# A change to a kernel

A Trainium2 kernel in Tile. Each change is traced through the code before it is run; then its result is given, and at the end why.

## The inputs

From the reference program:

~~~python
kernel_name = 'mk_seq_preln_d2_jaxref_r4_9938b0'
~~~

The reference program's inputs, by name, type and shape:

~~~text
L0_attn_x: float32 [4, 1024, 256]
L0_attn_W_qkv: float32 [256, 768]
L0_attn_W_out: float32 [256, 256]
L0_ffn_gate_w: float32 [256, 8]
L0_ffn_gate_b: float32 [8]
L0_ffn_rw1: float32 [8, 256, 512]
L0_ffn_rb1: float32 [8, 512]
L0_ffn_rw2: float32 [8, 256, 512]
L0_ffn_rb2: float32 [8, 512]
L0_ffn_rw3: float32 [8, 512, 256]
L0_ffn_rb3: float32 [8, 256]
L0_ffn_sw1: float32 [2, 256, 512]
L0_ffn_sb1: float32 [2, 512]
L0_ffn_sw2: float32 [2, 256, 512]
L0_ffn_sb2: float32 [2, 512]
L0_ffn_sw3: float32 [2, 512, 256]
L0_ffn_sb3: float32 [2, 256]
L1_attn_wq: float32 [256, 256]
L1_attn_bq: float32 [256]
L1_attn_wk: float32 [256, 256]
L1_attn_bk: float32 [256]
L1_attn_wv: float32 [256, 256]
L1_attn_bv: float32 [256]
L1_attn_wo: float32 [256, 256]
L1_attn_bo: float32 [256]
L1_attn_gamma: float32 [256]
L1_attn_beta: float32 [256]
L1_ffn_gate_w: float32 [256, 8]
L1_ffn_experts: float32 [8, 256, 256]
~~~

## The kernel

This version passes the check below. Parts that the changes do not touch are left out, as marked.

~~~python
from contextlib import ExitStack
import concourse.bass as bass
import concourse.tile as tile
from concourse import mybir
from concourse._compat import with_exitstack
from concourse.masks import make_identity
F32 = mybir.dt.float32
F32R = mybir.dt.float32r
BF16 = mybir.dt.bfloat16
I32 = mybir.dt.int32
U32 = mybir.dt.uint32
AF = mybir.ActivationFunctionType
ALU = mybir.AluOpType
AX = mybir.AxisListType
PSUM = bass.MemoryType.PSUM
P = 128
D = 256
NB = 4
S = 1024
NT = NB * S // P
UT = 4
UN = UT * P
NU = NT // UT
H = 16
DH = 16
WIN = 64
E = 8
FF = 512
NF = FF // P
CAP = S // E
# ... lines 31 to 67 left out
):
    nc = tc.nc
    mm = nc.tensor.matmul
# ... lines 71 to 80 left out
    def mm_on(*args, **kw):
        return on_tensor(nc.tensor.matmul, *args, **kw)
    def turn_on(*args, **kw):
        return on_tensor(nc.tensor.transpose, *args, **kw)
    const = ctx.enter_context(tc.tile_pool(name="const", bufs=1))
    small = ctx.enter_context(tc.tile_pool(name="small", bufs=3))
    work = ctx.enter_context(tc.tile_pool(name="work", bufs=3))
    banks = ctx.enter_context(ExitStack())
    sets = {}
    def open_banks(**sizes):
        banks.close()
        sets.clear()
        for name, n in sizes.items():
            sets[name] = banks.enter_context(
                tc.tile_pool(name=f"ps_{name}", bufs=n, space=PSUM)
            )
    def open_pairs():
        open_banks(two=3, acc=1, misc=1)
    def two_banks():
        return sets["two"].tile([P, 1024], F32, tag="two", name="two")
# ... lines 101 to 106 left out
        two = two_banks()
# ... lines 108 to 112 left out
    open_banks(one=7, acc=1)
    def one_bank():
        if "one" in sets:
            return lone_bank("one")
        turns.append(0)
        return acc_bank() if len(turns) % 2 else misc_bank()
    turns = []
    x_rows = x_in.rearrange("b s d -> (b s) d")
    out_rows = out.rearrange("b s d -> (b s) d")
    x_t = []
# ... lines 123 to 126 left out
    ident = const.tile([P, P], F32, tag="ident", name="ident")
# ... lines 128 to 137 left out
        base=-DH,
        pattern=[[-32, 4], [0, 32]],
        channel_multiplier=1,
    )
    minus_row = const.tile([P, 1], F32, tag="minus_row", name="minus_row")
    nc.vector.tensor_reduce(minus_row, dsel, AX.X, ALU.max, negate=True)
# ... lines 144 to 150 left out
    first_w.append(first_pool.tile([P, NF, D], F32, name="first2"))
# ... lines 152 to 173 left out
        for kc in range(2):
# ... lines 175 to 180 left out
        for kc in range(2):
# ... lines 182 to 191 left out
        rows = slice(0, 32 * len(tokens))
# ... lines 193 to 195 left out
        rows = slice(0, 32 * n)
# ... lines 197 to 260 left out
    with ExitStack() as lc:
        wpool = lc.enter_context(tc.tile_pool(name="a0_w", bufs=1))
        pool = lc.enter_context(tc.tile_pool(name="a0", bufs=2))
        ST = S // P
        LAG = 2
# ... lines 266 to 270 left out
        with tc.tile_pool(name="a0_raw", bufs=1) as rpool:
# ... lines 272 to 318 left out
        for n, row in enumerate((minus_row, first_row)):
# ... lines 320 to 486 left out
        def weigh(i: int):
# ... lines 488 to 514 left out
            for ab in range(2):
                heads = pt[:, 2 * ab : 2 * ab + 2].rearrange("p r g o c -> p (r g) o c")
                for h in range(2):
                    rows = slice(WIN * h, WIN * h + WIN)
                    for o in range(2):
                        part = heads[rows, :, o]
                        if o == h:
                            nc.gpsimd.affine_select(
                                out=part, in_=part, compare_op=ALU.is_ge, fill=0.0,
                                base=0, pattern=[[0, 8], [1, WIN]], channel_multiplier=-1,
# ... lines 525 to 527 left out
                        else:
                            nc.gpsimd.affine_select(
                                out=part, in_=part, compare_op=ALU.is_ge, fill=0.0,
                                base=-1, pattern=[[0, 8], [-1, WIN]], channel_multiplier=1,
# ... lines 532 to 573 left out
        AHEAD = 3
        EARLY = NT - UT - 4
        job, middle, late = [], [], []
# ... lines 577 to 596 left out
        def end_ffn():
# ... lines 598 to 600 left out
            unit = shared_steps(E, first_w, 0, glu, lambda f: glu[:, f, :])
# ... lines 602 to 623 left out
        for _ in project(0):
# ... lines 625 to 639 left out
        for i in range(NT + LAG + 2):
            last, m = i - LAG, i + AHEAD
# ... lines 642 to 660 left out
            if middle:
                next(middle[0])
                late.append(middle.pop())
            if AHEAD <= m - 1 < NT:
# ... lines 665 to 671 left out
            if 0 <= last < NT:
                sums(last, pts.pop(last), oT_ps)
                oTs[last] = work.tile([P, 512], F32, tag="oT", name="oT0", bufs=2)
                nc.scalar.copy(oTs[last], oT_ps)
        for _ in early_job:
            pass
        in_turn.clear()
        open_pairs()
    def paced(ins, other):
        tc.add_manual_dep(
            ins,
            other.name,
            mybir.DependencyInfo(mybir.DependencyClass.Sync, mybir.DependencyReason.DATA),
            reason="pace",
        )
# ... lines 687 to 696 stand in the diff
    expert_no_i = fpool.tile([P, E], I32, name="expert_no_i")
# ... lines 698 to 720 stand in the diff
    ffn0 = ExitStack()
    with ExitStack() as lc:
        wpool = ffn0.enter_context(tc.tile_pool(name="f0_w", bufs=1))
        spool = ffn0.enter_context(tc.tile_pool(name="f0_s", bufs=1))
        pool = ffn0.enter_context(tc.tile_pool(name="f0", bufs=2))
        f0pool = pool
# ... lines 727 to 743 left out
        for k in range(2):
            t = pool.tile([P, D], F32, tag="yr0", name="sb3_k", bufs=7)
# ... lines 746 to 752 left out
        nc.gpsimd.iota(down_i, pattern=[[-1, E]], base=E, channel_multiplier=0)
# ... lines 754 to 757 left out
        nc.gpsimd.affine_select(
            out=before_m, in_=before_m, compare_op=ALU.is_ge, fill=0.0,
            base=-1, pattern=[[1, P]], channel_multiplier=-1,
# ... lines 761 to 764 left out
        nc.gpsimd.iota(full_i, pattern=[[P, NT]], base=0, channel_multiplier=0)
# ... lines 766 to 780 left out
        def choose():
            def t2(name):
                return small.tile([P, NT, 1], F32, tag=f"{name}_g", name=name)
# ... lines 784 to 814 left out
        def shared(e: int, weights, u: int):
            glu = f0pool.tile([P, NF, UN], F32, tag="glu", name="glu")
            return shared_steps(
                e, weights, u, glu,
                lambda f: f0pool.tile([P, UN], F32, tag="act", name="act", bufs=3),
# ... lines 820 to 841 left out
        for _ in range(2):
            for done in shared(E, first_w, next(first_units)):
                keep(done, 1)
        ps = one_bank()
# ... lines 846 to 869 left out
        tiles = wpool.tile([P, 2, E], F32, name="tiles")
# ... lines 871 to 948 left out
        for job in todo:
# ... lines 950 to 1001 left out
        def up(xbT, ws, nt: int, n: int):
# ... lines 1003 to 1005 left out
            for f0 in range(0, NF, fs):
# ... lines 1007 to 1018 left out
                for ff in range(fs):
                    f = f0 + ff
                    act = pool.tile([P, BT], F32, tag="act", name="act_b", bufs=3)
                    nc.scalar.activation(
# ... lines 1023 to 1025 left out
                        bias=b_blk[0][:, f, n : n + 1],
# ... lines 1027 to 1062 left out
        last = None
        for m, (t0, nt, n) in enumerate(order):
            ws, b3_t, _ = ahead
# ... lines 1066 to 1072 left out
            last = glu, ws[2], b3_t, t0, nt
# ... lines 1074 to 1079 left out
    def wait(n: int):
        for _ in range(n):
            yield 0
    def gate_steps(i0: int, i1: int, bank, lag: int):
        std = small.tile([P, NT], F32, tag="std", name="std")
        nc.scalar.activation(std[:, i0:i1], mv_all[:, i0:i1, 1], AF.Sqrt, bias=eps_t)
        yield from wait(lag)
        nc.vector.reciprocal(rstd_all[:, i0:i1], std[:, i0:i1])
        yield from wait(lag)
# ... lines 1089 to 1101 left out
        yield from wait(2 * lag)
        xTs = []
        for j in range(0, i1 - i0, 2):
            pair = xns[j : j + 2]
            ps = bank()
            for h, xn in enumerate(pair):
                for kc in range(2):
                    c = (2 * h + kc) * P
                    turn_on(ps[:, c : c + P], xn[:, kc * P : (kc + 1) * P], ident)
            xT = gpool.tile([P, 4, P], F32, tag="xTg", name="xTg")
            n = 2 * len(pair)
            nc.scalar.copy(xT[:, :n, :].rearrange("p k t -> p (k t)"), ps[:, : n * P])
            xTs += [xT[:, 2 * h : 2 * h + 2, :] for h in range(len(pair))]
            yield 1
        yield from wait(lag)
        across = gates_across(bank(), gw1, [lambda kc, xT=xT: xT[:, kc, :] for xT in xTs])
        yield 1
        yield from wait(lag)
        nc.vector.tensor_scalar(
            gates[:, i0:i1, :],
            gates_down(bank(), across, i1 - i0),
            CLIP,
            None,
            ALU.max,
# ... lines 1126 to 1213 stand in the diff
        top_v = pool.tile([P, 4, 8], F32, tag="top_v", name="top_v", bufs=1)
        top_i = pool.tile([P, 4, 8], U32, tag="top_i", name="top_i", bufs=1)
        top_f = pool.tile([P, 4, 8], F32, tag="top_f", name="top_f", bufs=1)
        rounds = CAP // 8
        def of_round(k: int):
            return slice(32 * (k // 4), 32 * (k // 4) + 32), k % 4
        last = []
        def behind(do, *args, **kw):
            with ExitStack() as order:
                for ins in last:
                    order.enter_context(tc.issue_after(ins))
                last[:] = [do(*args, **kw).ins]
        for k in range(rounds):
            q, a = of_round(k)
            behind(nc.vector.max, out=top_v[q, a, :], in_=cur[q, a, :])
            yield 0
            if k + 1 < rounds:
                q1, a1 = of_round(k + 1)
                behind(
                    nc.vector.match_replace,
                    out=cur[q1, a1, :], in_to_replace=top_v[q, a, :], in_values=cur[q, a, :],
                    imm_value=-1.0,
                )
                yield 0
            if (k + 1) % (rounds // parts):
                continue
            part = (k + 1) * parts // rounds - 1
            rows = slice(part * P // parts, (part + 1) * P // parts)
            for a in range(4):
                behind(
                    nc.vector.max_index,
                    out=top_i[rows, a, :], in_max=top_v[rows, a, :], in_values=cur[rows, a, :],
                )
# ... lines 1247 to 1253 stand in the diff
                    for h in range(parts):
                        row = 64 * h + 32 * (j % 2) if parts == 2 else 32 * j
# ... lines 1256 to 1271 stand in the diff
            chosen[g, part] = slot_gate, slot_tok, slot_row
            after()
            yield 1
# ... lines 1275 to 1281 stand in the diff
                in_=xn_d[b][:, :],
                in_offset=bass.IndirectOffsetOnAxis(ap=slots[2][:, n : n + 1], axis=0),
            )
            xgs.append(xg)
        newest["rows"] = ga.ins
        return xgs
    def turned(xgs, pool):
        ps = one_bank()
        for h, xg in enumerate(xgs):
            for kc in range(2):
                c = (2 * h + kc) * P
                nc.tensor.transpose(ps[:, c : c + P], xg[:, kc * P : (kc + 1) * P], ident)
# ... lines 1294 to 1301 stand in the diff
                for kc in range(2):
                    mm(
                        ps[:, h * D : (h + 1) * D],
                        lhsT=xgT[:, 2 * h + kc, :],
                        rhs=w_all[:, (2 * m + h) % E, kc, :],
                        start=(kc == 0),
                        stop=(kc == 1),
                    )
            for h in range(2):
                b, e = divmod(2 * m + h, E)
                yg = pool.tile([P, D], F32, tag="yg", name="yg", bufs=4)
                nc.scalar.activation(
# ... lines 1314 to 1327 stand in the diff
            if part:
                order.enter_context(tc.issue_after(newest["ranks"]))
            xgT = turned(xgs, pool)
        ps = two_banks()
        for c in range(2):
            for kc in range(2):
                for h in range(2):
                    half = slice(64 * h, 64 * h + 64)
# ... lines 1336 to 1403 stand in the diff
        apool = lc.enter_context(tc.tile_pool(name="a1_e", bufs=2, side="right"))
        dram = lc.enter_context(tc.tile_pool(name="a1_d", bufs=2, space=bass.MemoryType.DRAM))
        HN = S // H
        HU = UN // HN
        NP = NT
# ... lines 1409 to 1413 left out
        for n, w in enumerate((wq, wk)):
# ... lines 1415 to 1417 left out
            nc.vector.tensor_scalar(
                w_t.rearrange("p k (d c) -> p k d c", c=H),
                w_raw.rearrange("p k (c d) -> p k d c", d=DH),
                1.0 if n else DH**-0.5, None, ALU.mult,
# ... lines 1422 to 1424 left out
        for n, b in enumerate((bq, bk)):
# ... lines 1426 to 1429 left out
        ps = one_bank()
# ... lines 1431 to 1440 left out
        HR = 4 * DH
# ... lines 1442 to 1457 left out
        newest = {}
        def project(u: int):
            xnT = normed[u] = apool.tile([P, 2, UN], F32, tag="xnT", name="xnT_a1", bufs=1)
            for jp in range(UT // 2):
# ... lines 1462 to 1469 left out
                yield from wait(3)
# ... lines 1471 to 1481 left out
            for n, w_t in enumerate(wqk_t):
# ... lines 1483 to 1493 left out
                for g in range(2):
                    bias = b_col[:, 2 * n + g : 2 * n + g + 1]
# ... lines 1496 to 1535 left out
        def load(p: int):
            u, i = divmod(p, UT)
            q_st, k_st = q_ring[p % RING].bitcast(F32), k_ring[p % RING].bitcast(F32)
            for hh in range(2):
# ... lines 1540 to 1542 left out
                for m in range(2):
                    row = HR * hh + 2 * DH * m
# ... lines 1545 to 1549 left out
        def maxima(p: int, j: int, kk: int, tops):
            q_st, k_st = q_ring[p % RING], k_ring[p % RING]
            if "one" in sets and kk:
                whole, sc = [], bank_pair()
            else:
                two = two_banks().rearrange("p (h c) -> p h c", h=2)
                whole, sc = [two], [two[:, 0], two[:, 1]]
            for hh in range(2):
                rows = slice(HR * hh, HR * hh + HR)
# ... lines 1559 to 1565 left out
            if whole:
                last = nc.vector.tensor_reduce(tops[:, :, j, kk], whole[0], AX.X, ALU.max)
            else:
                for hh in range(2):
                    last = nc.vector.tensor_reduce(
# ... lines 1571 to 1595 left out
        def scores(p: int, k: int, rp: int):
            q_st, k_st = q_ring[p % RING], k_ring[p % RING]
            sc = bank_pair()
            cols = slice(rp * 512, (rp + 1) * 512)
            for top in range(2):
                for hh in range(2):
                    rows = slice(HR * hh, HR * hh + HR)
# ... lines 1603 to 1667 left out
        def finish(i0: int, ys):
            n = len(ys)
            lag = 2 if i0 + n < NT else 0
            mv = small.tile([P, 4, 2], F32, tag="mv1", name="mv1")
            for j in range(n):
                st = small.tile([P, 6], F32, tag="st", name="st")
# ... lines 1674 to 1676 left out
            yield from wait(lag)
            std = small.tile([P, 4], F32, tag="std1", name="std1")
            nc.scalar.activation(std[:, :n], mv[:, :n, 1], AF.Sqrt, bias=eps_t)
            yield from wait(lag)
            rstd = small.tile([P, 4], F32, tag="rstd1", name="rstd1")
            nc.vector.reciprocal(rstd[:, :n], std[:, :n])
            yield from wait(lag)
            for j in range(n):
                x = x_t[i0 + j]
                v = nc.gpsimd if lag else nc.vector
                v.tensor_scalar(
                    ys[j], ys[j], mv[:, j, 0:1], rstd[:, j : j + 1], ALU.subtract, ALU.mult
                )
                v.tensor_tensor(ys[j], ys[j], gamma_b, ALU.mult)
                v.tensor_tensor(ys[j], ys[j], beta_b, ALU.add)
                v.tensor_tensor(x, x, ys[j], ALU.add)
                yield from wait(lag)
            yield from wait(2 * lag)
            for j in range(n):
                note(i0 + j)
# ... lines 1697 to 1733 stand in the diff
        def step(jobs) -> int:
            while jobs:
                did = next(jobs[0], None)
                if did is not None:
                    return did
                jobs.pop(0)
            return 0
        def some(idle: bool):
            with ExitStack() as behind:
                for ins in newest.values():
                    behind.enter_context(tc.issue_after(ins))
                step(between)
                step(aside)
                if step(outs) or step(projects) or step(gating) or idle:
                    step(sort)
        def all_of(jobs):
            while jobs:
                step(jobs)
        top_parts, noted = {}, []
        def maxima_step(m: int, kk: int):
            p, j = divmod(m, KT)
            if p >= NP:
                return
            if j == 0 and kk == 0:
                top_parts[p] = small.tile([P, 2, KT, 2], F32, tag="tops", name="tops")
            maxima(p, j, kk, top_parts[p])
            if j == KT - 1 and kk == 1:
                if "one" in sets:
                    noted.append(p)
                else:
                    max_rows(p, top_parts.pop(p))
# ... lines 1765 to 1771 stand in the diff
                in_=ys_d[:, :],
                in_offset=bass.IndirectOffsetOnAxis(ap=slots[k][:, i : i + 1], axis=0),
            )
            if behind is not None:
                paced(ga.ins, behind)
            landing.append((i, k, yr))
        def take(lag: int):
            while len(landing) > lag:
                i, k, yr = landing.pop(0)
                nc.vector.scalar_tensor_tensor(
                    x_t[i], yr, weight[k][:, i, :], x_t[i], ALU.mult, ALU.add
# ... lines 1783 to 1789 left out
        def fetches():
            note_some()
            yield 0
            for i, k in to_fetch:
                fetch(i, k, newest["scalar"])
                yield from wait(2)
                take(2)
                note_some()
            yield from wait(4)
# ... lines 1799 to 1834 left out
        for _ in beside:
            pass
        ffn0.close()
        gpool = fc.enter_context(tc.tile_pool(name="f1", bufs=2))
# ... lines 1839 to 1849 left out
        for _ in values(0):
# ... lines 1851 to 1855 left out
        aside.append(fetches())
        before, oT_ps = None, None
        open_banks(one=5, two=1, acc=1)
        in_turn.append("all")
        for s in range(NP * KT + 1):
            p, k = divmod(s, KT)
            if k == 0:
# ... lines 1863 to 1866 left out
                if p + 3 < NP:
                    load(p + 3)
                if p % UT == 3 and p + 5 < NP:
# ... lines 1870 to 1875 left out
            noted.clear()
            for half in range(2 if p < NP else 0):
                pts.append(scores(p, k, half))
                maxima_step(s + AHEAD, half)
            for half in range(2 if s else 0):
                sums(*divmod(s - 1, KT), half, before, oT_ps)
# ... lines 1882 to 1888 stand in the diff
                nc.scalar.copy(
                    oT.rearrange("p g h n -> p h g n"),
                    oT_ps.rearrange("p (h g n) -> p h g n", h=2, g=4),
                )
                outs.append(put_out(p - 1, oT))
        in_turn.clear()
        open_pairs()
        all_of(outs)
        while between or gating or sort or aside:
            for jobs in (between, gating, sort, aside):
                step(jobs)
    with ExitStack() as lc:
        wpool = lc.enter_context(tc.tile_pool(name="f2_w", bufs=1))
        pool = lc.enter_context(tc.tile_pool(name="f2", bufs=2))
        w_all = wide[:, :4].rearrange("p u k t -> p (u k t)").rearrange(
            "p (e k f) -> p e k f", e=E, k=2
        )
        nc.sync.dma_start(out=w_all, in_=experts.rearrange("e (k p) f -> p e k f", p=P))
        place_i = wide[:, 4].rearrange("p k t -> p (k t)").bitcast(I32)
        paced(
            nc.gpsimd.iota(place_i, pattern=[[1, S]], base=0, channel_multiplier=0).ins, last_xn[0]
# ... lines 1910 to 2017 stand in the diff
    "L0_ffn_rw1", "L0_ffn_rb1", "L0_ffn_rw2", "L0_ffn_rb2", "L0_ffn_rw3", "L0_ffn_rb3",
    "L0_ffn_sw1", "L0_ffn_sb1", "L0_ffn_sw2", "L0_ffn_sb2", "L0_ffn_sw3", "L0_ffn_sb3",
    "L1_attn_wq", "L1_attn_bq", "L1_attn_wk", "L1_attn_bk", "L1_attn_wv", "L1_attn_bv",
    "L1_attn_wo", "L1_attn_bo", "L1_attn_gamma", "L1_attn_beta",
    "L1_ffn_gate_w", "L1_ffn_experts",
]
_OUTS = [((NB, S, D), "float32")]
def kernel(**inputs):
# ... lines 2026 to 2028 left out
    from concourse import mybir as _mybir
    from concourse.bass_utils import run_bass_kernel_spmd as _run
    nc = _bacc.Bacc("TRN2", target_bir_lowering=False, num_devices=1)
    arrays, args = {}, []
    for name in _INS:
        a = _np.ascontiguousarray(inputs[name])
        arrays[f"in_{name}_dram"] = a
        args.append(nc.dram_tensor(f"in_{name}_dram", a.shape, _mybir.dt.from_np(a.dtype), kind="ExternalInput").ap())
    for i, (shape, dtype) in enumerate(_OUTS):
        dt = _mybir.dt.from_np(_np.dtype(dtype))
        args.append(nc.dram_tensor(f"out_{i}_dram", shape, dt, kind="ExternalOutput").ap())
# ... lines 2040 to 2044 left out
~~~

## The check

Each version is built for the chip and then run in the instruction-level simulator with its race detector on. The run must end, and the outputs must be finite and agree with the reference within bounds. A version can fail by a data race, a semaphore race, a deadlock, NaN or inf, wrong values, a read of memory that it has not written, or a refusal by the build. The simulator fills memory that was never written with NaN and refuses most reads of bytes that still belong to an earlier tile. Tile gives a tile its slot at its first write; tiles of one tag take their slots in the order in which the code first writes them, while other ready work may be reordered; a deadlock over slots is found when the kernel is built. The race detector takes semaphore waits and drains, with what follows from them, as order. Queue order serves between TensorE's matmuls and transposes, except in the row-tile case below; on another engine it does not order a compute instruction's write after an earlier compute instruction's read, whatever the distance. It also counts as data races, when nothing orders them, two engines on one PSUM bank and 32-partition quadrant, reads included; two matmuls from different row tiles of one tiling mode into one bank and quadrant; and two Pool instructions in which different Q7 cores both read or both write the same 16 partitions, the cores being counted from each operand's start partition. A wait on an engine's compute instruction covers its earlier compute instructions. Most reads of SBUF or PSUM bytes last written under another tensor's name are refused, padding included.

## Change 1, to the kernel above

~~~diff
--- before.py
+++ after.py
@@ -687,10 +687,8 @@
     fc = ctx.enter_context(ExitStack())
     fpool = fc.enter_context(tc.tile_pool(name="f1_w", bufs=1))
     fdram = fc.enter_context(tc.tile_pool(name="f1_d", bufs=1, space=bass.MemoryType.DRAM))
-    GB = 2
-    GE = GB * E
     TB = S // P
-    GT = GB * TB
+    SEQS = (range(NB - 1), range(NB - 1, NB))
     gw1 = fpool.tile([P, 2, 32], F32, name="gw1")
     nc.vector.memset(gw1, 0.0)
     nc.sync.dma_start(out=gw1[:, :, :E], in_=gate1_w.rearrange("(k p) e -> p k e", p=P))
@@ -698,23 +696,14 @@
     nc.gpsimd.iota(expert_no_i, pattern=[[1, E]], base=0, channel_multiplier=0)
     expert_no = fpool.tile([P, 1, E], F32, name="expert_no")
     nc.vector.tensor_copy(expert_no[:, 0, :], expert_no_i)
-    first_slot = fpool.tile([P, 1, E], F32, name="first_slot")
-    nc.vector.tensor_scalar(first_slot, expert_no, float(CAP), -1.0, ALU.mult, ALU.add)
-    place1_i = fpool.tile([P, 1], I32, name="place1_i")
-    nc.gpsimd.iota(place1_i, pattern=[[0, 1]], base=1, channel_multiplier=1)
-    place1 = fpool.tile([P, 1], F32, name="place1")
-    nc.vector.tensor_copy(place1, place1_i)
     gates = fpool.tile([P, NT, E], F32, name="gates")
     xn_d = [fdram.tile([S, D], F32, name=f"xn_d{b}") for b in range(NB)]
-    y_d = [fdram.tile([E * CAP + 1, D], F32, name=f"y_d{b}") for b in range(NB)]
-    rank_d = [fdram.tile([S * E, 1], F32, name=f"rank_d{b}") for b in range(GB)]
-    none = fpool.tile([P, S * E // P], F32, name="none")
+    y_d = [fdram.tile([(1 + CAP) * E, D], F32, name=f"y_d{b}") for b in range(NB)]
+    none = fpool.tile([4 * E, D // 4], F32, name="none")
     nc.gpsimd.memset(none, 0.0)
-    for b in range(GB):
-        nc.gpsimd.dma_start(out=rank_d[b].rearrange("(p n) o -> p (n o)", p=P), in_=none)
     for b in range(NB):
         nc.gpsimd.dma_start(
-            out=y_d[b][E * CAP :, :].rearrange("o (p n) -> (o p) n", p=4), in_=none[:4, :]
+            out=y_d[b][:E, :].rearrange("o (p n) -> (o p) n", p=4), in_=none
         )
     ones1 = fpool.tile([P, P], F32, name="ones1")
     nc.gpsimd.memset(ones1, 1.0)
@@ -1126,88 +1115,48 @@
         )
         yield 1
     def share_steps(g: int, bank, lag: int):
-        mine = gates[:, g * GT : (g + 1) * GT, :]
-        by_seq = mine.rearrange("p (b t) e -> p b t e", b=GB)
+        n = len(SEQS[g])
+        mine = gates[:, SEQS[g][0] * TB : (SEQS[g][-1] + 1) * TB, :]
+        by_seq = mine.rearrange("p (b t) e -> p b t e", b=n)
         for _ in range(8):
-            part = small.tile([P, GB, E], F32, tag="part", name="part")
+            part = gpool.tile([P, n, E], F32, tag=f"part{g}", name="part")
             nc.vector.tensor_reduce(part, by_seq.rearrange("p b t e -> p b e t"), AX.X, ALU.add)
             for _ in range(lag):
                 yield 0
             ps = bank()
             mm_on(
-                ps[:, :GE], lhsT=ones1, rhs=part.rearrange("p b e -> p (b e)"),
+                ps[:, : n * E], lhsT=ones1, rhs=part.rearrange("p b e -> p (b e)"),
                 start=True, stop=True,
             )
-            rc = small.tile([P, GB, 1, E], F32, tag="rc", name="rc")
-            nc.vector.reciprocal(rc[:, :, 0, :], ps[:, :GE].rearrange("p (b e) -> p b e", b=GB))
-            nc.vector.tensor_tensor(by_seq, by_seq, rc.to_broadcast([P, GB, TB, E]), ALU.mult)
-            rsum = small.tile([P, GT, 1], F32, tag="rsum", name="rsum")
+            rc = gpool.tile([P, n, 1, E], F32, tag=f"rc{g}", name="rc")
+            nc.vector.reciprocal(
+                rc[:, :, 0, :], ps[:, : n * E].rearrange("p (b e) -> p b e", b=n)
+            )
+            nc.vector.tensor_tensor(by_seq, by_seq, rc.to_broadcast([P, n, TB, E]), ALU.mult)
+            rsum = gpool.tile([P, n * TB, 1], F32, tag=f"rsum{g}", name="rsum")
             nc.vector.tensor_reduce(rsum[:, :, 0], mine, AX.X, ALU.add)
             nc.vector.reciprocal(rsum, rsum)
-            nc.vector.tensor_tensor(mine, mine, rsum.to_broadcast([P, GT, E]), ALU.mult)
+            nc.vector.tensor_tensor(
+                mine, mine, rsum.to_broadcast([P, n * TB, E]), ALU.mult
+            )
             yield 1
-    def choose_steps(g: int, bank, chosen, after):
-        by_tile = gpool.tile([P, TB, GE], F32, tag="by_tile", name="by_tile", bufs=1)
-        nc.vector.tensor_copy(
-            by_tile.rearrange("p t (b e) -> p t b e", b=GB),
-            gates[:, g * GT : (g + 1) * GT, :].rearrange("p (b t) e -> p t b e", b=GB),
-        )
-        yield 0
-        cur = gpool.tile([GE, S], F32, tag="cur", name="cur")
-        for hf in range(2):
-            ps = bank()
-            for t in range(TB // 2):
-                turn_on(
-                    ps[:GE, t * P : (t + 1) * P], by_tile[:, hf * TB // 2 + t, :], ident
-                )
-            nc.vector.tensor_copy(cur[:, hf * 512 : (hf + 1) * 512], ps[:GE, :])
-            yield 1
-        top_v = gpool.tile([GE, CAP], F32, tag="top_v", name="top_v", bufs=1)
-        top_i = gpool.tile([GE, CAP], U32, tag="top_i", name="top_i", bufs=1)
-        for k in range(CAP // 8):
-            eight = slice(8 * k, 8 * k + 8)
-            nc.vector.max(out=top_v[:, eight], in_=cur)
-            yield 0
-            nc.vector.max_index(out=top_i[:, eight], in_max=top_v[:, eight], in_values=cur)
-            yield 0
-            if k < CAP // 8 - 1:
-                nxt = gpool.tile([GE, S], F32, tag="cur", name="cur")
-                nc.vector.match_replace(
-                    out=nxt, in_to_replace=top_v[:, eight], in_values=cur, imm_value=-1.0
-                )
-                cur = nxt
-                yield 0
-        top_f = gpool.tile([GE, CAP], F32, tag="top_f", name="top_f", bufs=1)
-        nc.vector.tensor_copy(top_f, top_i)
-        ps = bank()
-        turn_on(ps[:, :GE], top_v, ident[:GE, :GE])
-        turn_on(ps[:, GE : 2 * GE], top_f, ident[:GE, :GE])
-        slot_gate = gpool.tile([P, GE], F32, tag="slot_gate", name="slot_gate", bufs=1)
-        nc.vector.tensor_copy(slot_gate, ps[:, :GE])
-        slot_tok = gpool.tile([P, GE], F32, tag="slot_tok", name="slot_tok", bufs=1)
-        nc.vector.tensor_copy(slot_tok, ps[:, GE : 2 * GE])
-        slot_row = gpool.tile([P, GE], I32, tag="slot_row", name="slot_row", bufs=1)
-        nc.vector.tensor_copy(slot_row, slot_tok)
-        chosen[g] = slot_gate, slot_tok, slot_row
-        after()
-        yield 1
     last_xn = []
-    def choose_halves(g: int, bank, chosen, after, pool, parts: int = 2):
-        by_tile = pool.tile([P, TB, 2, GE], F32, tag="by_tile", name="by_tile", bufs=1)
-        for n in range(2):
+    def choose_parts(g: int, bank, after, parts: int):
+        pool, seqs = gpool, SEQS[g]
+        nr = len(seqs) * E
+        by_tile = pool.tile([P, TB, 32], F32, tag="by_tile", name="by_tile", bufs=1)
+        for n in range(32 // E):
+            b = seqs[n % len(seqs)]
             nc.vector.tensor_copy(
-                by_tile[:, :, n].rearrange("p t (b e) -> p t b e", b=GB),
-                gates[:, g * GT : (g + 1) * GT, :].rearrange("p (b t) e -> p t b e", b=GB),
+                by_tile[:, :, n * E : (n + 1) * E], gates[:, b * TB : (b + 1) * TB, :]
             )
         yield 0
         cur = pool.tile([P, 4, S], F32, tag="cur", name="cur", bufs=1)
         for hf in range(2):
             ps = bank()
             for t in range(TB // 2):
-                nc.tensor.transpose(
-                    ps[:32, t * P : (t + 1) * P],
-                    by_tile[:, hf * TB // 2 + t].rearrange("p n e -> p (n e)"),
-                    ident,
+                turn_on(
+                    ps[:32, t * P : (t + 1) * P], by_tile[:, hf * TB // 2 + t], ident
                 )
             nc.vector.tensor_copy(cur[:32, 0, hf * 512 : (hf + 1) * 512], ps[:32, :])
             yield 1
@@ -1247,7 +1196,7 @@
                 yield 0
             behind(nc.vector.tensor_copy, top_f[rows], top_i[rows])
             ps = bank()
-            n = GE // parts
+            n = nr // parts
             for k0, top in enumerate((top_v, top_f)):
                 for j in range(part * 4 // parts, (part + 1) * 4 // parts):
                     q = slice(32 * j, 32 * j + 32)
@@ -1256,16 +1205,16 @@
                         with ExitStack() as order:
                             if part:
                                 order.enter_context(tc.issue_after(newest["ranks"]))
-                            mm(
+                            mm_on(
                                 ps[row : row + 32, k0 * n : (k0 + 1) * n],
                                 lhsT=top[q].rearrange("p a i -> p (a i)"),
-                                rhs=ident[q, 32 * j + h : 32 * j + GE : parts],
+                                rhs=ident[q, 32 * j + h : 32 * j + nr : parts],
                                 start=True,
                                 stop=True,
                             )
-            slot_gate = pool.tile([P, n], F32, tag=f"slot_gate{part}", name="slot_gate", bufs=1)
-            slot_tok = pool.tile([P, n], F32, tag=f"slot_tok{part}", name="slot_tok", bufs=1)
-            slot_row = pool.tile([P, n], I32, tag=f"slot_row{part}", name="slot_row", bufs=1)
+            slot_gate = pool.tile([P, n], F32, name=f"slot_gate{g}{part}", bufs=1)
+            slot_tok = pool.tile([P, n], F32, name=f"slot_tok{g}{part}", bufs=1)
+            slot_row = pool.tile([P, n], I32, name=f"slot_row{g}{part}", bufs=1)
             nc.vector.tensor_copy(slot_tok, ps[:, n : 2 * n])
             nc.vector.tensor_copy(slot_row, slot_tok)
             nc.scalar.copy(slot_gate, ps[:, :n])
@@ -1275,7 +1224,7 @@
     def take_rows(slots, columns, pool):
         xgs = []
         for b, n in columns:
-            xg = pool.tile([P, D], F32, tag="xg", name="xg", bufs=16)
+            xg = pool.tile([P, D], F32, tag="xg", name="xg", bufs=24)
             ga = nc.gpsimd.indirect_dma_start(
                 out=xg[:, :],
                 out_offset=None,
@@ -1294,8 +1243,10 @@
         xgT = pool.tile([P, 4, P], F32, tag="xgT", name="xgT", bufs=3)
         nc.scalar.copy(xgT.rearrange("p k t -> p (k t)"), ps)
         return xgT
+    def slots_of(b: int, e: int, first: int, n: int):
+        return y_d[b].rearrange("(r e) d -> e r d", e=E)[e, 1 + first : 1 + first + n, :]
     def experts_on(g: int, xgs, pool, w_all):
-        slot_gate = chosen[g][0]
+        slot_gate = chosen[g, 0][0]
         def product(m: int, xgT):
             ps = two_banks()
             for h in range(2):
@@ -1314,14 +1265,15 @@
                     yg, ps[:, h * D : (h + 1) * D], AF.Copy,
                     scale=slot_gate[:, 2 * m + h : 2 * m + h + 1],
                 )
-                nc.sync.dma_start(out=y_d[g * GB + b][e * CAP : (e + 1) * CAP, :], in_=yg)
-        last = None
-        for m in range(GE // 2 + 1):
-            if m < GE // 2:
+                nc.sync.dma_start(out=slots_of(SEQS[g][b], e, 0, CAP), in_=yg)
+        n, last = len(xgs) // 2, None
+        for m in range(n + 1):
+            if m < n:
                 xgT = turned(xgs[2 * m : 2 * m + 2], pool)
             if m:
                 product(m - 1, last)
             last = xgT
+            yield m
     def half_experts(g: int, part: int, m: int, xgs, pool, w_all):
         slot_gate = chosen[g, part][0]
         with ExitStack() as order:
@@ -1336,68 +1288,32 @@
                     mm(
                         ps[half, c * D : (c + 1) * D],
                         lhsT=xgT[:, 2 * c + kc, half],
-                        rhs=w_all[:, (2 * (m + c) + h) % E, kc, :],
+                        rhs=w_all[:, 2 * (m + c) + h, kc, :],
                         start=(kc == 0),
                         stop=(kc == 1),
                     )
         for c in range(2):
-            b = (m + c) // (E // 2)
             yg = pool.tile([P, D], F32, tag="yg", name="yg", bufs=4)
             nc.scalar.activation(
                 yg, ps[:, c * D : (c + 1) * D], AF.Copy, scale=slot_gate[:, m + c : m + c + 1]
             )
             for h in range(2):
-                row = ((2 * (m + c) + h) % E) * CAP + 64 * part
                 newest["outputs"] = nc.sync.dma_start(
-                    out=y_d[g * GB + b][row : row + 64, :], in_=yg[64 * h : 64 * h + 64, :]
+                    out=slots_of(SEQS[g][0], 2 * (m + c) + h, 64 * part, 64),
+                    in_=yg[64 * h : 64 * h + 64, :],
                 ).ins
-    def sources(rank, n: int):
-        def t3(name, e=E):
-            return gpool.tile([P, GT, e], F32, tag=name, name=name, bufs=2)[:, :n]
-        key = t3("key")
-        nc.vector.tensor_scalar(key, rank, float(E), None, ALU.mult)
-        nc.vector.tensor_tensor(key, key, expert_no.to_broadcast([P, n, E]), ALU.add)
-        best = t3("best", 1)
-        nc.vector.tensor_reduce(best[:, :, 0], key, AX.X, ALU.max)
-        nc.vector.tensor_tensor(key, key, best.to_broadcast([P, n, E]), ALU.is_equal)
-        nc.vector.tensor_tensor(rank, rank, first_slot.to_broadcast([P, n, E]), ALU.add)
-        nc.vector.tensor_tensor(key, key, rank, ALU.mult)
-        taken = t3("taken", 1)[:, :, 0]
-        nc.vector.tensor_scalar(taken, best[:, :, 0], E - 0.5, None, ALU.is_gt)
-        src_f = t3("src_f", 1)[:, :, 0]
-        nc.vector.tensor_reduce(src_f, key, AX.X, ALU.add)
-        nc.vector.scalar_tensor_tensor(
-            src_f, src_f, -float(E * CAP), taken, ALU.add, ALU.mult
-        )
-        nc.vector.tensor_scalar(src_f, src_f, float(E * CAP), None, ALU.add)
-        src_row = gpool.tile([P, GT], I32, tag="src_row", name="src_row", bufs=2)[:, :n]
-        newest["numbers"] = nc.vector.tensor_copy(src_row, src_f).ins
-        return src_row
-    taken = []
-    def back(b: int, t: int, src_row, n: int, adder, rows):
+    def back(b: int, t: int, src_row):
         i = b * TB + t
-        yr = rows.tile([P, D], F32, tag=f"yr{b // GB}", name="yr", bufs=16)
         nc.gpsimd.indirect_dma_start(
-            out=yr[:, :],
+            out=x_t[i][:, :],
             out_offset=None,
             in_=y_d[b][:, :],
-            in_offset=bass.IndirectOffsetOnAxis(ap=src_row[:, n : n + 1], axis=0),
-        )
-        adder.tensor_tensor(yr, yr, x_t[i], ALU.add)
-        taken.append((i, yr))
-    def put_taken():
-        with tc.issue_after(newest["outputs"]):
-            for i, yr in taken:
-                nc.sync.dma_start(out=out_rows[i * P : (i + 1) * P, :], in_=yr)
-        taken.clear()
-    def read_ranks():
-        rank = gpool.tile([P, GT, E], F32, tag="rank", name="rank", bufs=1)
-        for b in range(GB):
-            nc.sync.dma_start(
-                out=rank[:, b * TB : (b + 1) * TB, :],
-                in_=rank_d[b].rearrange("(t p e) o -> p t (e o)", p=P, e=E),
-            )
-        return rank
+            in_offset=bass.IndirectOffsetOnAxis(ap=src_row[:, t : t + 1], axis=0),
+            compute_op=ALU.add,
+        )
+    def put(b: int):
+        for i in range(b * TB, (b + 1) * TB):
+            nc.sync.dma_start(out=out_rows[i * P : (i + 1) * P, :], in_=x_t[i])
     chosen = {}
     with ExitStack() as lc:
         wpool = lc.enter_context(tc.tile_pool(name="a1_w", bufs=1, side="right"))
@@ -1697,37 +1613,14 @@
                 yield 0
             yield from wait(lag)
             gating.append(gate_steps(i0, i0 + n, misc_bank, 2 if lag else 0))
-            if i0 + n == GT:
+            if i0 + n == len(SEQS[0]) * TB:
                 gating.append(share_steps(0, misc_bank, 2))
                 gating.append(then(lambda: sort.append(
-                    choose_steps(0, misc_bank, chosen, chose)
+                    choose_parts(0, misc_bank, lambda: None, 1)
                 )))
         def then(f):
             f()
             yield 0
-        def chose():
-            aside.append(ranks())
-        def ranks():
-            slot_tok = chosen[0][1]
-            at = gpool.tile([P, GB, E], F32, tag="at", name="at", bufs=1)
-            nc.vector.scalar_tensor_tensor(
-                at, slot_tok.rearrange("p (b e) -> p b e", b=GB), float(E),
-                expert_no.to_broadcast([P, GB, E]), ALU.mult, ALU.add,
-            )
-            at_i = gpool.tile([P, GE], I32, tag="at_i", name="at_i", bufs=1)
-            nc.vector.tensor_copy(at_i, at.rearrange("p b e -> p (b e)"))
-            yield 0
-            for n in range(GE):
-                sc = nc.gpsimd.indirect_dma_start(
-                    out=rank_d[n // E][:, :],
-                    out_offset=bass.IndirectOffsetOnAxis(ap=at_i[:, n : n + 1], axis=0),
-                    in_=place1[:, :],
-                    in_offset=None,
-                )
-                tc.declare_no_dep(sc.ins, group="to_ranks", reason="places differ")
-                tc.add_to_no_dep_group("to_ranks", sc.ins)
-                paced(sc.ins, newest["scalar"])
-                yield from wait(2)
         AHEAD = 12
         KT = 8
         outs, projects, between, gating, sort, aside = [], [], [], [], [], []
@@ -1765,7 +1658,9 @@
         pools = {"yr": f0pool}
         landing, whole = [], []
         def fetch(i: int, k: int, behind=None):
-            yr = pools["yr"].tile([P, D], F32, tag="yr0", name="yr0", bufs=7)
+            yr = pools["yr"].tile(
+                [P, D], F32, tag="yr0", name="yr0", bufs=7 if pools["yr"] is f0pool else 4
+            )
             ga = nc.gpsimd.indirect_dma_start(
                 out=yr[:, :],
                 out_offset=None,
@@ -1882,7 +1777,7 @@
             for n in due:
                 max_rows(n, top_parts.pop(n))
             for half in range(2):
-                some(half == 0 and k % 4 == 0)
+                some(half == 0 or s + AHEAD >= NP * KT)
             before = pts
             if k == 0 and s:
                 oT = work.tile([P, 4, 2, HN], F32, tag="oT", name="oT1", bufs=2)
@@ -1910,108 +1805,145 @@
         )
         place = wide[:, 5].rearrange("p k t -> p (k t)")
         nc.gpsimd.tensor_copy(place, place_i)
-        slot_col = wpool.tile([P, 2, E // 2, E], BF16, name="slot_col")
-        nc.gpsimd.memset(slot_col, 0.0)
+        whole_col = wpool.tile([P, E, E], BF16, name="whole_col")
+        half_col = wpool.tile([P, 2, E // 2, E], BF16, name="half_col")
+        nc.gpsimd.memset(whole_col, 0.0)
+        nc.gpsimd.memset(half_col, 0.0)
+        slot_i = wpool.tile([P, E], I32, name="slot_i")
+        nc.gpsimd.iota(slot_i, pattern=[[0, E]], base=1, channel_multiplier=1)
+        nc.gpsimd.tensor_scalar(
+            whole_col.rearrange("p n e -> p (n e)")[:, :: E + 1], slot_i, 0.5, None, ALU.mult
+        )
         for h in range(2):
-            slot_i = wpool.tile([P, 2, E // 2], I32, name=f"slot_i{h}")
+            half_i = wpool.tile([P, 2, E // 2], I32, name=f"half_i{h}")
             nc.gpsimd.iota(
-                slot_i, pattern=[[64, 2], [0, E // 2]], base=1 - 64 * h, channel_multiplier=1
+                half_i, pattern=[[64, 2], [0, E // 2]], base=1 - 64 * h, channel_multiplier=1
             )
             half = slice(64 * h, 64 * h + 64)
             for part in range(2):
                 nc.gpsimd.tensor_scalar(
-                    slot_col.rearrange("p n m e -> p n (m e)")[half, part, h :: E + 2],
-                    slot_i[half, part, :], 0.5 + 0.5 * part, None, ALU.mult,
-                )
-        RB = 32 * (GB - 1) + E
-        sums_to = wpool.tile([RB, 1 + S], F32, name="sums_to")
-        nc.gpsimd.memset(sums_to, 0.0)
-        nc.gpsimd.memset(sums_to[:, 0:1], -0.5 * (64 * 65 // 2))
-        def run(job):
-            for _ in job:
-                pass
-        columns = [(n // E, n) for n in range(GE)]
-        xgs0 = take_rows(chosen[0], columns, pool)
-        run(share_steps(1, one_bank, 0))
+                    half_col.rearrange("p n m e -> p n (m e)")[half, part, h :: E + 2],
+                    half_i[half, part, :], 0.5, None, ALU.mult,
+                )
+        times_e = []
+        for n, by in enumerate((E, -E)):
+            unit = wpool.tile([P, P], F32, name=f"times_e{n}")
+            nc.gpsimd.tensor_scalar(unit, ident, float(by), None, ALU.mult)
+            times_e.append(unit)
+        first_sum = -0.5 * (CAP * (CAP + 1) // 2)
+        n0 = len(SEQS[0])
+        sums_to = wpool.tile([32 * (n0 - 1) + E, 1 + S], F32, name="sums_to")
+        nc.gpsimd.memset(sums_to[:, 0:1], first_sum)
+        last_sums = wpool.tile([E, 1 + S], F32, name="last_sums")
+        nc.gpsimd.memset(last_sums[:, 0:1], first_sum)
+        def half_less(g: int, part: int):
+            tok = chosen[g, part][1]
+            less = wpool.tile([P, tok.shape[1]], F32, name=f"half_less{g}{part}")
+            nc.vector.tensor_scalar(less, tok, -1.0, 0.5, ALU.mult, ALU.add)
+            return less
+        def signs(ps, less, n: int, col, start: bool, stop: bool):
+            hot = pool.tile([P, S], BF16, tag="hot", name="hot", bufs=3)
+            nc.scalar.activation(hot, place, AF.Sign, bias=less[:, n : n + 1])
+            for hf in range(2):
+                newest["ranks"] = mm(
+                    ps[:, hf * 512 : (hf + 1) * 512],
+                    lhsT=col,
+                    rhs=hot[:, hf * 512 : (hf + 1) * 512],
+                    start=start,
+                    stop=stop,
+                ).ins
+        def sources(rows, mine):
+            ps = one_bank()
+            for t in range(TB):
+                key = ps[:, t * E : (t + 1) * E]
+                mm(key, lhsT=ones1[:1], rhs=expert_no[:1, 0], start=True, stop=False)
+                for n, unit in enumerate(times_e):
+                    mm(
+                        key,
+                        lhsT=rows[:, t * P + 1 - n : (t + 1) * P + 1 - n],
+                        rhs=unit[mine, mine],
+                        start=False,
+                        stop=(n == 1),
+                    )
+            src_row = gpool.tile([P, TB], I32, tag="src_row", name="src_row")
+            nc.vector.tensor_reduce(
+                src_row, ps[:, : TB * E].rearrange("p (t e) -> p t e", t=TB), AX.X, ALU.max
+            )
+            return src_row
+        less0 = half_less(0, 0)
+        xgs0 = take_rows(chosen[0, 0], [(n // E, n) for n in range(n0 * E)], pool)
+        rank0 = two_banks()
+        expert_jobs = experts_on(0, xgs0, pool, w_all)
+        def sign_jobs():
+            for n in range(n0 * E):
+                b, e = divmod(n, E)
+                mine = slice(32 * b, 32 * b + E)
+                signs(rank0[mine], less0, n, whole_col[:, e, :], e == 0, e == E - 1)
+                if e == E - 1:
+                    nc.scalar.copy(sums_to[mine, 1:], rank0[mine, :])
+                yield n
+        def rank_jobs(b: int):
+            mine = slice(32 * b, 32 * b + E)
+            return sources(sums_to[mine], mine)
+        def backs(b: int, src_row):
+            for t in range(TB):
+                back(b, t, src_row)
+        sign_job = sign_jobs()
+        for n, _ in enumerate(share_steps(1, one_bank, 0)):
+            if n:
+                next(expert_jobs)
+            if n > 1:
+                next(sign_job)
         ready = []
-        choose = choose_halves(1, one_bank, chosen, lambda: ready.append(0), wpool)
+        choose = choose_parts(1, one_bank, lambda: ready.append(0), 2)
         for _ in range(4):
             next(choose)
-        experts_on(0, xgs0, pool, w_all)
-        for _ in range(8):
+        next_b = 0
+        for n, _ in enumerate(expert_jobs):
             next(choose)
-        src_row = sources(read_ranks(), GT)
-        rest = iter([(b, t) for b in range(GB) for t in range(TB)])
-        def some_back(n: int):
-            with tc.issue_after(newest["rows"]):
-                for _ in range(n):
-                    b, t = next(rest)
-                    back(b, t, src_row, b * TB + t, nc.gpsimd, pool)
-        columns = [(GB + m // (E // 2), m) for m in range(E)]
-        rank_ps = two_banks()
-        def ranks_of(part: int, m: int):
-            tok = chosen[1, part][1][:, m : m + 1]
-            hot = pool.tile([P, S], BF16, tag="hot", name="hot", bufs=3)
-            if part:
-                newest["hot"] = nc.vector.tensor_scalar(hot, place, tok, None, ALU.is_equal).ins
-            else:
-                nc.scalar.activation(hot, place, AF.Sign, bias=half_less[:, m : m + 1])
-            b, mb = divmod(m, E // 2)
-            for hf in range(2):
-                newest["ranks"] = mm(
-                    rank_ps[32 * b : 32 * b + E, hf * 512 : (hf + 1) * 512],
-                    lhsT=slot_col[:, part, mb, :],
-                    rhs=hot[:, hf * 512 : (hf + 1) * 512],
-                    start=(mb == 0),
-                    stop=(mb == E // 2 - 1),
-                ).ins
-        some_back(7)
-        while not ready:
+            for _ in range(3):
+                if next(sign_job, None) == (next_b + 1) * E + 1:
+                    backs(next_b, rank_jobs(next_b))
+                    next_b += 1
+        while next_b == 0 or not ready:
             next(choose)
-        half_less = wpool.tile([P, E], F32, name="half_less")
-        nc.vector.tensor_scalar(half_less, chosen[1, 0][1], -1.0, 0.5, ALU.mult, ALU.add)
+            if next(sign_job, None) == (next_b + 1) * E + 1:
+                backs(next_b, rank_jobs(next_b))
+                next_b += 1
+        put(0)
+        for _ in sign_job:
+            pass
+        columns = [(NB - 1, m) for m in range(E // 2)]
+        rank1 = two_banks()[:E]
+        def last_signs(part: int, m: int, less):
+            signs(
+                rank1, less, m, half_col[:, part, m, :],
+                part == m == 0, part == 1 and m == E // 2 - 1,
+            )
+        less = half_less(1, 0)
         xgs = take_rows(chosen[1, 0], columns, pool)
-        for m in range(0, E, 2):
+        for b in range(next_b, n0):
+            backs(b, rank_jobs(b))
+        for m in range(0, E // 2, 2):
             half_experts(1, 0, m, xgs[m : m + 2], pool, w_all)
             for c in range(2):
-                ranks_of(0, m + c)
+                last_signs(0, m + c, less)
             next(choose)
-        for b in range(GB):
-            nc.scalar.copy(sums_to[32 * b : 32 * b + E, 1:], rank_ps[32 * b : 32 * b + E, :])
-        put_taken()
-        some_back(7)
-        run(choose)
+        for b in range(1, n0):
+            with tc.issue_after(newest["outputs"]):
+                put(b)
+        for _ in choose:
+            pass
+        less = half_less(1, 1)
         xgs = take_rows(chosen[1, 1], columns, pool)
-        some_back(2)
-        src_rows = []
-        for b in range(GB):
-            for m in range(b * E // 2, (b + 1) * E // 2, 2):
-                for c in range(2):
-                    ranks_of(1, m + c)
-                half_experts(1, 1, m, xgs[m : m + 2], pool, w_all)
-            mine = slice(32 * b, 32 * b + E)
-            if b == 0:
-                rank_half = wpool.tile([RB, S], F32, name="rank_half")
-                with tc.issue_after(newest["hot"]):
-                    nc.vector.tensor_tensor(
-                        rank_half, sums_to[:, 1:], sums_to[:, :S], ALU.subtract
-                    )
-            rankT = pool.tile([P, S], F32, tag="rankT", name="rankT")
-            nc.vector.tensor_tensor(rankT[mine], rank_ps[mine, :], rank_half[mine], ALU.add)
-            ps = one_bank()
-            for t in range(TB):
-                nc.tensor.transpose(
-                    ps[:, t * E : (t + 1) * E], rankT[mine, t * P : (t + 1) * P],
-                    ident[mine, mine],
-                )
-            rank = gpool.tile([P, TB, E], F32, tag="rank1", name="rank1")
-            nc.scalar.copy(rank.rearrange("p n e -> p (n e)"), ps[:, : TB * E])
-            src_rows.append(sources(rank, TB))
-        with tc.issue_after(newest["numbers"]):
-            for b in range(GB):
-                for t in range(TB):
-                    back(GB + b, t, src_rows[b], t, nc.vector, pool)
-        put_taken()
+        for m in range(E // 2):
+            last_signs(1, m, less)
+        nc.scalar.copy(last_sums[:, 1:], rank1)
+        for m in range(0, E // 2, 2):
+            half_experts(1, 1, m, xgs[m : m + 2], pool, w_all)
+        src_row = sources(last_sums, slice(0, E))
+        backs(NB - 1, src_row)
+        put(NB - 1)
 _INS = [
     "L0_attn_x", "L0_attn_W_qkv", "L0_attn_W_out",
     "L0_ffn_gate_w", "L0_ffn_gate_b",
~~~

### Trace

1. The hunks, in order.
- `GB`, `GE`, `GT` give way to `SEQS` = sequences (0,1,2) and (3).
- `first_slot`, `place1`, `rank_d` go; `y_d[b]` becomes [1032, 256]; `none` [32, 64] zeroes rows 0..7.
- `share_steps`: `part`, `rc`, `rsum` move to `gpool`, tags per g.
- `choose_steps` goes; `choose_parts` serves both groups: `by_tile` [P, 8, 32], `cur` [P, 4, S] in `gpool`, `mm_on` into one bank, `slot_*` named per g and part.
- `xg` 16 to 24 slots.
- `slots_of`: row (1+r)·8+e; `experts_on` becomes a generator.
- Old `sources`, `put_taken`, `read_ranks` go; `back` gathers with `compute_op=ALU.add` into `x_t[i]`; `put` stores `x_t`.
- The sort starts after tile 24; `ranks` goes; `yr0` has 4 slots outside `f0pool`; `some` steps the sort more often.
- The tail: `whole_col`, `half_col`, `times_e`, `sums_to`, `last_sums`, `signs`, new `sources`, `rank0`, `rank1`, a new emission order.

2. Zero rows. `y_d[b][:E]` is 8×256 values, viewed as (8·4)×64, matching `none`. `slots_of` writes rows 8..1031 (r = 1..128), the tensor's last row being 1031. In bounds.

3. `choose_parts(0, misc_bank, ..., 1)`. nr = n = 24. `by_tile` columns take b = 0,1,2,0, all 32 written. With parts = 1, `(k + 1) % (rounds // parts)` is zero only at k = 15, rows 0..127. For j = 0..3: `lhsT=top[q]` is [32, 32] from partition 32j, `rhs` [32, 24], output `ps[32j:32j+32, k0*24:...]`. Could different row tiles meet in one bank and quadrant? Row tile j writes quadrant j only, and the k0 = 0 and k0 = 1 writes to a quadrant share the row tile. Each has `start=True, stop=True`; clearing bits leaves data. The vector and scalar readers of `ps` are in the passing form, and Tile serializes same-bank engine pairs. For parts = 2, g = 1: n = 4, column m of rows 64h.. is expert 2m+h, which agrees with `w_all[:, 2 * (m + c) + h]` (max 2·3+1 = 7).

4. Rank arithmetic. `hot` = sign(place − tok + 0.5); `whole_col` holds 0.5·(p+1) ≤ 64 on its diagonal, exact in bf16. The sum before token 0 is −0.5·8256, which equals `first_sum`; the difference of neighbours is slot+1 or 0. `sources` forms e + 8·sums[tok+1] − 8·sums[tok] = 8·rank + e; n = 0 takes columns from t·128+1 with +8, n = 1 from t·128 with −8. Untaken tokens get 7, a zero row. For `rank1`, both parts use 0.5 with slots 1..64 and 65..128, total again 8256. The maximum picks the largest rank, ties to the larger expert, as the old key did. Each `key` group is issued whole before the next `start=True`, so cleared bits harm nothing.

5. Row tiles inside `sources`. The first matmul of each group has `lhsT=ones1[:1]`, `rhs=expert_no[:1, 0]`: K = 1 at partition 0. The next two have `lhsT=sums_to[mine]`, `rhs=unit[mine, mine]`, K = 8 at partition 32b. All write `key`, 128 partitions of one bank. For b = 0 and for `last_sums` all start at partition 0: one row tile. For b = 1 they start at 32, for b = 2 at 64. The Trainium skill, "TensorE: Matmul & The Clock Gate", ties the row tile to the operands' start partition, so row tile 0 and row tile 32 (or 64) write the same bank and quadrants, the same columns even. K = 1 and K = 8 both fit a 32-row tile with 128 columns: one tiling mode. The calls use plain `mm`, and Tile gives two TensorE instructions queue order only, which the check does not accept across row tiles. The Trainium skill, "PSUM — Partial Sum Buffer", says software must synchronize such writes. Does a wait close it? For t ≥ 1 every operand has long been ready, and nothing from another engine stands between the `ones1` matmul and the `unit` matmul; a wait on ScalarE's copy at t = 0 does not follow from the first matmul's completion. This pair is unordered on every schedule, if b = 1 is reached with the run intact.

6. Emission order. `share_steps` yields 8 times: `expert_jobs` advances 7 (m = 0..6), `sign_job` 6 (n = 0..5). `experts_on` has n = 12, so 13 yields; six remain (m = 7..12). Trip m emits `product(m - 1)`. Sign values: trip m=7: 6,7,8; m=8: 9,10,11; m=9: 12..14; m=10: 15..17; m=11: 18..20; m=12: 21..23. The trigger (next_b+1)·8+1 is 9 at m = 8 (products 0..7 emitted; sequence 0 needs 0..3) and 17 at m = 10 (products 0..9; sequence 1 needs 4..7). 25 never comes, so b = 2 runs in `range(next_b, n0)`. The copies at n = 7, 15, 23 precede their `sources`. Every `y_d` write is emitted before its gather, and `rank_jobs(1)` is reached at m = 10.

7. PSUM slots. `two` has 3 slots: `rank0` stays live through n = 23, products rotate in the other two, `rank1` is first written after `rank0`'s last matmul, and `half_experts` has a free slot. `one_bank` alternates acc and misc; each user's readers are emitted before the next. `signs` operands all start at partition 0; `rank0[mine]` lies in quadrant b, one group per bank and quadrant. `hot` (3 slots) is consumed at once. `xg`: 24 tiles fill 24 slots, the later four reuse slots freed by transposes emitted earlier. `src_row` has 2 slots; the third waits on gathers already queued. No cycle appears. `by_tile`, `cur`, `top_*` are reused by g = 1 after g = 0 ends in `while ... sort`.

8. Unwritten bytes. `sums_to` [72, 1025] lost its full memset; only rows 32b..32b+7 are read, column 0 from the memset, 1.. from the copy. `last_sums` likewise. `newest["ranks"]` and `newest["outputs"]` are set before use.

9. New operands. The accumulating gather is issued from GpSimd, which the Trainium skill, "DMA: Bandwidth & Descriptors", requires for accumulation; each destination element is named once, and Tile tracks `x_t[i]` for `put`. Pool instructions read and write from equal start partitions. The reduce reads PSUM on VectorE and writes int32 of exact integers below 1032.

10. Space. `cur` in `gpool` is 16 KiB against 2×4 KiB before, now live during attention; `yr0` drops 3 KiB if its pool changes (lines left out). In the tail `xg` adds 8 KiB while 32 KiB of `yr` go. The total cannot be formed from the printed lines. The bodies of `on_tensor` and lines 1214–1255 are partly left out.

11. Weighing. Values, bounds, first writes and slots close. Space in the attention phase stays open but unshown. The fault the printed lines show is step 5: in `sources` for b = 1, matmuls from row tiles 0 and 32 into one bank and quadrant with queue order alone. The forecast is a data race reported there.

Verdict before the run: it fails with a data race (chance of passing: 14 in 100).

### Result

The version failed with a data race.

~~~text
PsumBankConflict: PSUM bank conflict (core 0): PE WRITE(acc_23902) and the earlier PE WRITE(acc_23902) both use PSUM bank 6, partitions 0-31, and nothing orders them: the earlier instruction is PE instruction #12010 and engine PE is only synchronized with PE instructions through #12003. PSUM collision: two Tensor Engine matmuls from different row tiles (stationary operands at SBUF partitions 32 and 0, tiling mode 32x128) write the same PSUM bank quadrant (partitions 0-127 and 0-127) without ordering. The PE array runs different row tiles of one tiling mode concurrently; on trn2 this is NRT error 1004 (PSUM_COLLISION) at 4 or more fp32 columns per matmul and silently wrong sums at 1-2 columns.
Prior Instruction I-23905 :  PE Matmult out=[dt.float32@acc_23902_set:[[512, 128], [1, 8]]] in=[dt.float32@times_e1_23371_set+4128:[[128, 8], [1, 8]], dt.float32@sums_to_23373_set+32800:[[1025, 8], [1, 128]]] start_tensor_calc=False stop_tensor_calc=True tile_size=(32, 128) tile_position=(32, 0) 
Current Instruction I-23906 :  PE Matmult out=[dt.float32@acc_23902_set+8:[[512, 128], [1, 8]]] in=[dt.float32@expert_no_6888_set:[[8, 1], [1, 8]], dt.float32@ones1_6905_set:[[128, 1], [1, 128]]] start_tensor_calc=True stop_tensor_calc=False tile_size=(32, 128) tile_position=(0, 0) 
~~~

## Trying a fix

Step 5 found it. I-23905 is the `times_e1` product of t = 0 in `sources` for b = 1, row tile 32; I-23906 is the `ones1` product of t = 1, row tile 0. Both write bank 6. The constant row must start at `mine.start`, also for b = 2.

~~~diff
--- before.py
+++ after.py
@@ -1857,5 +1857,6 @@
             for t in range(TB):
                 key = ps[:, t * E : (t + 1) * E]
-                mm(key, lhsT=ones1[:1], rhs=expert_no[:1, 0], start=True, stop=False)
+                one = slice(mine.start, mine.start + 1)
+                mm(key, lhsT=ones1[one], rhs=expert_no[one, 0], start=True, stop=False)
                 for n, unit in enumerate(times_e):
                     mm(
~~~

`ones1` and `expert_no` hold the same values on every partition, so the sums stay equal. Each `sources` call now uses one row tile, 0, 32 or 64, where queue order serves, and a reused bank waits for its reader. No tile or byte is added. The open risk is the code after the stop, never simulated so far: b = 2, the accumulating gathers and the `rank1` groups. Chance of passing: 80 in 100.

The patched version passed the check.

The run confirms that the whole kernel passes the check, so `b = 2`, the accumulating gathers and the `rank1` groups hold there; the patched version was not run on a chip. The patch cures the fault: within each `sources` call the writes now share one row tile. It adds no wait and takes back no part of the change. The printed code shows no other place to mend. The try called the accumulating gathers never simulated. Those for `b = 0` are emitted before the matmuls that stopped the first run, so some of them may already have been simulated.

## Why change 1 failed

The deciding rule, from the message and the Trainium skill, "PSUM — Partial Sum Buffer", is that writes from different row tiles of one tiling mode into one bank and quadrant need software synchronization, whatever their columns. Before the change, no group in `sources` mixed row tiles: it worked on VectorE, and the transposes that fed it took both operands from `mine`. A chip would likely be harmed too (not run): message and page agree on error 1004 at this width.

The trace in hindsight. The forecast before the first run was right, and step 5 decided it. One count is short: step 7 gives four later `xg` tiles, but `take_rows` is called twice more with four columns each, eight in all, which did not bear on the verdict. The reported pair is not the one step 5 described, `ones1` then `unit` on the same columns, but the last `unit` matmul of t = 0 and the `ones1` matmul of t = 1, on neighbouring columns. The pair within t = 0 went unreported, likely ordered by a wait, against the step's aside on ScalarE's copy. Steps 3 and 10 rested on left-out lines (`on_tensor`, the pool of `yr0`). Step 10 also calls lines 1214–1255 partly left out, but all of them are printed, in the kernel or in the diff. The build succeeded, which settles the open space doubt and the slots of step 7. The patched version's pass bears out the rest of the new tail under the check.

To carry over. When matmuls that write one bank take their operands from different SBUF start partitions, such as a constant row at partition 0 beside data at `32 * b`, list each matmul's row tile for every b. Every pair from different row tiles of one tiling mode that writes the same bank and quadrant needs a wait or a drain between its two writes, whether or not they are consecutive or in one group.
